# A change to a kernel

A Trainium2 kernel in Tile for eight cores. Each change is traced through the code before it is run; then its result is given, and at the end why.

## The inputs

From the reference program:

~~~python
kernel_name = 'mk_flamingo_gated_d1_seqx_r4_a44805'
~~~

The reference program's inputs, by name, type and shape, before any split over the cores:

~~~text
x: bfloat16 [2, 1024, 256]
ctx_1024: bfloat16 [2, 77, 256]
g_xattn: bfloat16 [1]
g_ffn: bfloat16 [1]
L0_xattn_Wq: bfloat16 [256, 256]
L0_xattn_bq: bfloat16 [256]
L0_xattn_Wk: bfloat16 [256, 256]
L0_xattn_bk: bfloat16 [256]
L0_xattn_Wv: bfloat16 [256, 256]
L0_xattn_bv: bfloat16 [256]
L0_ffn_gamma: bfloat16 [256]
L0_ffn_beta: bfloat16 [256]
L0_ffn_router_w: bfloat16 [8, 256]
L0_ffn_W1: bfloat16 [8, 256, 1024]
L0_ffn_W2: bfloat16 [8, 1024, 256]
~~~

## The kernel

This version passes the check below.

~~~python
import math
from concourse import bass, mybir
from concourse.libnrt import PhysicalAddress
from concourse.masks import make_identity, make_upper_triangular
from concourse.replica_groups import get_dma_mask_from_physical, logical_to_physical_core_id
BF = mybir.dt.bfloat16
F32 = mybir.dt.float32
I32 = mybir.dt.int32
ACT = mybir.ActivationFunctionType
OP = mybir.AluOpType
AX = mybir.AxisListType
EPS = 1e-5
TEMP = 1.5
S = 77
E = 8
C = 128
def input_shard_spec():
    return {"x": (None, ("core_a", "core_b", "hbm"), None)}
def kernel(tc, ins, outs):
    nc = tc.nc
    V, A, T, G = nc.vector, nc.scalar, nc.tensor, nc.gpsimd
    ET = mybir.EngineType
    out = outs[0]
    x, ctx = ins["x"], ins["ctx_1024"]
    def mm(o, l, r, start=True, stop=True):
        return T.matmul(o, lhsT=l, rhs=r, start=start, stop=stop)
    with (
        tc.sbuf_pool(name="const", bufs=1) as cp,
        tc.sbuf_pool(name="wp", bufs=1) as wp,
        tc.sbuf_pool(name="hp", bufs=2) as hp,
        tc.psum_pool(name="pyt", bufs=1) as pyt,
        tc.psum_pool(name="pmm", bufs=2) as pmm,
        tc.manual_schedule(engines={ET.PE, ET.DVE, ET.Activation, ET.Pool, ET.SP}),
    ):
        def ps(shape, dt=F32, name="mm"):
            return pmm.tile(shape, dt, name=name, tag="mm")
        xs = cp.tile([128, 2, 256], BF, name="xs")
        cs = cp.tile([S, 2, 256], BF, name="cs")
        wk = cp.tile([128, 2, 256], BF, name="wk")
        wq = cp.tile([128, 2, 256], BF, name="wq")
        wv = cp.tile([128, 2, 256], BF, name="wv")
        rw = cp.tile([8, 256], BF, name="rw")
        rows = cp.tile([1, 5, 256], BF, name="rows")
        gx = cp.tile([1, 2], BF, name="gx")
        def wload(eng, t, n):
            eng.dma_start(out=t[:], in_=ins[n].rearrange("(k p) f -> p k f", p=128))
        def rload(eng, i, n):
            eng.dma_start(out=rows[:, i, :], in_=ins["L0_" + n][:].unsqueeze(0))
        nhalf = cp.tile([128, 1], F32, name="nhalf")
        V.memset(nhalf[:], -0.5)
        dummy = cp.tile([128, 2], F32, name="dummy")
        nc.sync.dma_start(out=xs[:], in_=x.rearrange("b p d -> p b d"))
        nc.scalar.dma_start(out=cs[:], in_=ctx.rearrange("b s d -> s b d"))
        A.activation(out=dummy[:, 0:1], in_=nhalf[:], func=ACT.Exp)
        wload(nc.sync, wk, "L0_xattn_Wk")
        wload(nc.scalar, wq, "L0_xattn_Wq")
        wload(nc.sync, wv, "L0_xattn_Wv")
        w1, w2 = [], []
        for e in range(E):
            w1.append(cp.tile([128, 2, 1024], BF, name=f"w1_{e}"))
            w2.append(cp.tile([128, 8, 256], BF, name=f"w2_{e}"))
            w1v = ins["L0_ffn_W1"][e].rearrange("(k p) f -> p k f", p=128)
            w2v = ins["L0_ffn_W2"][e].rearrange("(k p) f -> p k f", p=128)
            n = 4 if e < 2 else 1
            for i in range(n):
                c = slice(i * 1024 // n, (i + 1) * 1024 // n)
                nc.sync.dma_start(out=w1[e][:, :, c], in_=w1v[:, :, c])
            for lo, hi in [(2 * i, 2 * i + 2) for i in range(4)] if e < 2 else (
                    ((0, 8),) if e < E - 1 else ((0, 4), (4, 7), (7, 8))):
                nc.sync.dma_start(out=w2[e][:, lo:hi], in_=w2v[:, lo:hi])
        rload(nc.gpsimd, 1, "xattn_bk")
        rload(nc.gpsimd, 0, "xattn_bq")
        ident = cp.tile([128, 128], BF, name="ident")
        make_identity(nc, ident[:])
        nc.gpsimd.dma_start(out=gx[:, 0:1], in_=ins["g_xattn"][:].unsqueeze(0))
        rload(nc.gpsimd, 2, "xattn_bv")
        ones = cp.tile([128, 128], BF, name="ones")
        V.memset(ones[:], 1.0)
        YT = [pyt.tile([128, 2, 256], F32, name=f"YT{i}") for i in range(2)]
        zf = cp.tile([128, 512], BF, name="zf")
        V.memset(zf[:], 0.0)
        def warm(n):
            for i in range(n):
                mm(YT[i % 2][:].rearrange("p a d -> p (a d)"), zf[:, 0:128], zf[:])
        warm(5)
        hs7 = cp.tile([128, 8, 256], BF, name="hs7")
        yw7 = cp.tile([128, 2, 256], BF, name="yw7")
        V.memset(yw7[:], 0.0)
        YTs = cp.tile([128, 2, 768], BF, name="YTs")
        V.memset(YTs[:], 0.0)
        off9 = cp.tile([128, 9], F32, name="off9")
        V.memset(off9[:], 0.0)
        one8 = cp.tile([128, 8], F32, name="one8")
        V.memset(one8[:], 1.0)
        etemp = cp.tile([128, 16], F32, name="etemp")
        V.memset(etemp[:], math.exp(1.0 / TEMP))
        with tc.psum_pool(name="pa", bufs=4) as pap:
            def pa(shape, dt=F32, name="pa"):
                return pap.tile(shape, dt, name=name, tag="pa")
            def transposes(dst, src, b):
                for k in range(2):
                    T.transpose(dst[k][:, b * 128 : (b + 1) * 128], src[b][:, k * 128 : (k + 1) * 128], ident[:])
            def column(o, r):
                for k in range(2):
                    mm(o[:, k : k + 1], rows[:, r, k * 128 : (k + 1) * 128], ones[0:1, 0:1])
            pct = pa([128, 2, 2, S + 1], BF, name="pct")
            for b in range(2):
                for k in range(2):
                    T.transpose(pct[:, k, b, 0:S], cs[:, b, k * 128 : (k + 1) * 128], ident[0:S, 0:S])
            ctxT = wp.tile([128, 2, 2, S], BF, name="ctxT")
            A.copy(out=ctxT[:], in_=pct[:, :, :, 0:S])
            warm(1)
            st = wp.tile([128, 2, 6], F32, name="st")
            mv = wp.tile([128, 2, 2], F32, name="mv")
            rs = wp.tile([128, 2], F32, name="rs")
            xh = [wp.tile([128, 256], BF, name=f"xh{b}") for b in range(2)]
            for b in range(2):
                V.bn_stats(out=st[:, b], in_=xs[:, b])
            for b in range(2):
                V.bn_aggr(out=mv[:, b], in_=st[:, b])
            V.tensor_scalar_add(out=rs[:], in0=mv[:, :, 1], scalar1=EPS)
            G.tensor_tensor(out=rs[:], in0=rs[:], in1=nhalf[:].to_broadcast([128, 2]), op=OP.pow)
            for b in range(2):
                V.tensor_scalar(out=xh[b][:], in0=xs[:, b], scalar1=mv[:, b, 0:1], scalar2=rs[:, b : b + 1],
                                op0=OP.subtract, op1=OP.mult)
            nc.gpsimd.dma_start(out=rw[:], in_=ins["L0_ffn_router_w"][:])
            rload(nc.gpsimd, 3, "ffn_gamma")
            rload(nc.gpsimd, 4, "ffn_beta")
            nc.gpsimd.dma_start(out=gx[:, 1:2], in_=ins["g_ffn"][:].unsqueeze(0))
            upper = cp.tile([128, 128], BF, name="upper")
            make_upper_triangular(nc, upper[:], val=1.0, diag=True)
            iota_i = cp.tile([128, 256], I32, name="iota_i")
            G.iota(iota_i[:], pattern=[[1, 256]], base=1, channel_multiplier=0)
            iota = cp.tile([128, 256], BF, name="iota")
            G.tensor_copy(out=iota[:], in_=iota_i[:])
            G.memset(hs7[:], 0.0)
            pk = [pa([128, 2, S], name=f"pk{j}") for j in range(2)]
            for j in range(2):
                for k in range(2):
                    mm(pk[j][:], wk[:, k, j * 128 : (j + 1) * 128], ctxT[:, k], k == 0, k == 1)
            pcA = pa([128, 5], name="pcA")
            column(pcA[:, 0:2], 1)
            column(pcA[:, 2:4], 0)
            mm(pcA[:, 4:5], ones[0:1, :], gx[:, 0:1])
            pxt = [ps([128, 256], BF, name=f"pxt{k}") for k in range(2)]
            transposes(pxt, xh, 0)
            cA = cp.tile([128, 5], F32, name="cA")
            V.tensor_copy(out=cA[:], in_=pcA[:])
            bk, bq = cA[:, 0:2], cA[:, 2:4]
            tg = cp.tile([128, 2], F32, name="tg")
            bqs = cp.tile([128, 2], F32, name="bqs")
            V.tensor_scalar_mul(out=bqs[:], in0=bq, scalar1=1.0 / 16)
            kT = wp.tile([128, 2, 2, S], BF, name="kT")
            for j in range(2):
                A.activation(out=kT[:, j], in_=pk[j][:], func=ACT.Identity, bias=bk[:, j : j + 1])
            transposes(pxt, xh, 1)
            xT = [wp.tile([128, 256], BF, name=f"xT{k}") for k in range(2)]
            A.copy(out=xT[0][:], in_=pxt[0][:])
            V.tensor_copy(out=xT[1][:], in_=pxt[1][:])
            v = [wp.tile([S, 256], BF, name=f"v{b}") for b in range(2)]
            def values(b):
                pv = pa([S, 256], name=f"pv{b}")
                for k in range(2):
                    mm(pv[:], ctxT[:, k, b, :], wv[:, k, :], k == 0, False)
                mm(pv[:], ones[0:1, 0:S], rows[:, 2, :], False, True)
                A.copy(out=v[b][:], in_=pv[:])
            values(0)
            pq = [ps([128, 256], name=f"pq{j}") for j in range(2)]
            qT = [wp.tile([128, 256], BF, name=f"qT{j}") for j in range(2)]
            for j in range(2):
                for k in range(2):
                    mm(pq[j][:], wq[:, k, j * 128 : (j + 1) * 128], xT[k][:], k == 0, k == 1)
            A.activation(out=qT[0][:], in_=pq[0][:], func=ACT.Identity, bias=bqs[:, 0:1], scale=1.0 / 16)
            V.tensor_scalar(out=qT[1][:], in0=pq[1][:], scalar1=bq[:, 1:2], scalar2=1.0 / 16, op0=OP.add, op1=OP.mult)
            values(1)
            psc = pa([128, 2, S], name="psc")
            for b in range(2):
                for j in range(2):
                    mm(psc[:, b], qT[j][:, b * 128 : (b + 1) * 128], kT[:, j, b, :], j == 0, j == 1)
            warm(2)
            nmx = wp.tile([128, 2], F32, name="nmx")
            V.tensor_reduce(out=nmx[:], in_=psc[:], axis=AX.X, op=OP.max, negate=True)
            P = [wp.tile([128, S], BF, name=f"P{b}") for b in range(2)]
            sm = wp.tile([128, 2], F32, name="sm")
            A.activation(out=tg[:, 0:1], in_=cA[:, 4:5], func=ACT.Tanh)
            for b in range(2):
                A.activation(out=P[b][:], in_=psc[:, b], func=ACT.Exp, bias=nmx[:, b : b + 1],
                             accum_out=sm[:, b : b + 1])
            A.activation(out=dummy[:, 1:2], in_=nhalf[:], func=ACT.Silu)
            PT = [wp.tile([S, 128], BF, name=f"PT{b}") for b in range(2)]
            tr = wp.tile([128, 2], F32, name="tr")
            pav = []
            for b in range(2):
                ppt = pa([S, 128], BF, name=f"ppt{b}")
                T.transpose(ppt[:], P[b][:], ident[:])
                V.tensor_copy(out=PT[b][:], in_=ppt[:])
                if b == 0:
                    V.reciprocal(out=sm[:], in_=sm[:])
            V.tensor_scalar_mul(out=tr[:], in0=sm[:], scalar1=tg[:, 0:1])
            for b in range(2):
                pav.append(ps([128, 256], name=f"pav{b}"))
                mm(pav[b][:], PT[b][:], v[b][:])
            prw = pa([128, 2, 8], BF, name="prw")
            for k in range(2):
                T.transpose(prw[:, k], rw[:, k * 128 : (k + 1) * 128], ident[0:8, 0:8])
            rwT = wp.tile([128, 2, 8], BF, name="rwT")
            A.copy(out=rwT[:], in_=prw[:])
            pcB = pa([128, 5], name="pcB")
            column(pcB[:, 0:2], 3)
            column(pcB[:, 2:4], 4)
            mm(pcB[:, 4:5], ones[0:1, :], gx[:, 1:2])
            cB = cp.tile([128, 5], F32, name="cB")
            A.copy(out=cB[:], in_=pcB[:])
            gam, bet = cB[:, 0:2], cB[:, 2:4]
            rwg = wp.tile([128, 2, 8], BF, name="rwg")
            btb = wp.tile([128, 2, 128], BF, name="btb")
            for k in range(2):
                A.activation(out=rwg[:, k], in_=prw[:, k], func=ACT.Copy, scale=gam[:, k : k + 1])
            for k in range(2):
                A.activation(out=btb[:, k], in_=ones[:], func=ACT.Copy, scale=bet[:, k : k + 1])
            A.activation(out=tg[:, 1:2], in_=cB[:, 4:5], func=ACT.Tanh)
            warm(7)
            x2 = [wp.tile([128, 256], F32, name=f"x2_{b}") for b in range(2)]
            st2 = wp.tile([128, 2, 6], F32, name="st2")
            mv2 = wp.tile([128, 2, 2], F32, name="mv2")
            rr = wp.tile([128, 2], F32, name="rr")
            nm = wp.tile([128, 2], F32, name="nm")
            ry = wp.tile([128, 2], F32, name="ry")
            zc = [wp.tile([128, 256], BF, name=f"zc{b}") for b in range(2)]
            z = [wp.tile([128, 256], BF, name=f"z{b}") for b in range(2)]
            for b in range(2):
                V.scalar_tensor_tensor(out=x2[b][:], in0=pav[b][:], scalar=tr[:, b : b + 1], in1=xs[:, b],
                                       op0=OP.mult, op1=OP.add)
            for b in range(2):
                V.bn_stats(out=st2[:, b], in_=x2[b][:])
            for b in range(2):
                V.bn_aggr(out=mv2[:, b], in_=st2[:, b])
            V.tensor_scalar(out=rr[:], in0=mv2[:, :, 1], scalar1=1.0 + EPS, scalar2=EPS * EPS,
                            op0=OP.mult, op1=OP.add)
            V.tensor_scalar_add(out=ry[:], in0=mv2[:, :, 1], scalar1=EPS)
            G.tensor_tensor(out=rr[:], in0=rr[:], in1=nhalf[:].to_broadcast([128, 2]), op=OP.pow)
            G.tensor_tensor(out=ry[:], in0=ry[:], in1=nhalf[:].to_broadcast([128, 2]), op=OP.pow)
            for b in range(2):
                V.tensor_scalar(out=zc[b][:], in0=x2[b][:], scalar1=mv2[:, b, 0:1], scalar2=None, op0=OP.subtract)
            every0 = cp.tile([128, 7, 256], BF, name="every0")
            pbw = pa([128, 8], name="pbw")
            for k in range(2):
                mm(pbw[:], btb[:, k], rwT[:, k], k == 0, k == 1)
            bw = wp.tile([128, 8], F32, name="bw")
            A.copy(out=bw[:], in_=pbw[:])
            plg = [ps([128, 8], name=f"plg{b}") for b in range(2)]
            zT = [wp.tile([128, 2, 128], BF, name=f"zT{b}") for b in range(2)]
            for b in range(2):
                pzt = pa([128, 2, 128], BF, name="pzt")
                for k in range(2):
                    T.transpose(pzt[:, k], zc[b][:, k * 128 : (k + 1) * 128], ident[:])
                if b == 0:
                    A.copy(out=zT[b][:], in_=pzt[:])
                else:
                    V.tensor_copy(out=zT[b][:], in_=pzt[:])
            warm(1)
            for b in range(2):
                for k in range(2):
                    mm(plg[b][:], zT[b][:, k], rwg[:, k], k == 0, k == 1)
            warm(3)
            V.scalar_tensor_tensor(out=nm[:], in0=mv2[:, :, 0], scalar=-1.0, in1=rr[:], op0=OP.mult, op1=OP.mult)
            for b in range(2):
                A.activation(out=z[b][:], in_=x2[b][:], func=ACT.Identity, scale=rr[:, b : b + 1], bias=nm[:, b : b + 1])
            lg = wp.tile([128, 2, 8], F32, name="lg")
            for b in range(2):
                V.scalar_tensor_tensor(out=lg[:, b], in0=plg[b][:], scalar=rr[:, b : b + 1], in1=bw[:],
                                       op0=OP.mult, op1=OP.add)
            m8 = wp.tile([128, 2, 8], F32, name="m8")
            mask = wp.tile([128, 2, 8], BF, name="mask")
            for b in range(2):
                V.max(out=m8[:, b], in_=lg[:, b])
            V.tensor_tensor(out=mask[:], in0=lg[:], in1=m8[:, :, 1:2].to_broadcast([128, 2, 8]), op=OP.is_ge)
            dl = wp.tile([128, 2, 8], F32, name="dl")
            V.tensor_tensor(out=dl[:], in0=lg[:], in1=m8[:, :, 0:1].to_broadcast([128, 2, 8]), op=OP.subtract)
            ex = wp.tile([128, 2, 8], F32, name="ex")
            G.tensor_tensor(out=ex[:].rearrange("p b e -> p (b e)"), in0=etemp[:],
                            in1=dl[:].rearrange("p b e -> p (b e)"), op=OP.pow)
            prk = ps([128, 2, 8], name="prk")
            mm(prk[:, 0], upper[:], mask[:, 0])
            mm(prk[:, 1], ones[:], mask[:, 0], True, False)
            mm(prk[:, 1], upper[:], mask[:, 1], False, True)
            pcn = pa([128, 8], name="pcn")
            mm(pcn[:], ones[:], mask[:, 0], True, False)
            mm(pcn[:], ones[:], mask[:, 1], False, True)
            warm(1)
            warm(1)
            pos = wp.tile([128, 2, 8], F32, name="pos")
            V.tensor_tensor(out=pos[:], in0=prk[:], in1=mask[:], op=OP.mult)
            cni = wp.tile([1, 8], I32, name="cni")
            V.tensor_scalar_max(out=cni[:], in0=pcn[0:1], scalar1=1.0)
            cnf = wp.tile([128, 8], F32, name="cnf")
            V.tensor_copy(out=cnf[:], in_=pcn[:])
        with tc.psum_pool(name="ph", bufs=2) as php:
            sels, xgs, hss = {}, {}, {}
            def sel_(e, bs=(0, 1)):
                if 0 in bs:
                    sels[e] = [hp.tile([128, 256], BF, name=f"sel{b}", tag=f"sel{b}", bufs=4) for b in range(2)]
                for b in bs:
                    V.tensor_scalar(out=sels[e][b][:], in0=iota[:], scalar1=pos[:, b, e : e + 1],
                                    scalar2=None, op0=OP.is_equal)
            def shaped(ap, r):
                return ap if r is None else ap.shape_from_register(r)
            def gather(e):
                rp, ra, rv = (pregs[e], aregs[9 + e], vregs[e]) if e >= 0 else (None, None, None)
                pg = [ps([128, 256], name=f"pg{k}") for k in range(2)]
                for b in range(2):
                    for k in range(2):
                        mm(shaped(pg[k][:], rp), z[b][:, k * 128 : (k + 1) * 128], shaped(sels[e][b][:], rp),
                           b == 0, b == 1)
                xgs[e] = [hp.tile([128, 256], BF, name=f"xg{k}", tag=f"xg{k}", bufs=3) for k in range(2)]
                A.activation(out=shaped(xgs[e][0][:], ra), in_=shaped(pg[0][:], ra), func=ACT.Identity,
                             scale=gam[:, 0:1], bias=bet[:, 0:1])
                V.tensor_scalar(out=shaped(xgs[e][1][:], rv), in0=shaped(pg[1][:], rv),
                                scalar1=gam[:, 1:2], scalar2=bet[:, 1:2], op0=OP.mult, op1=OP.add)
            def up(e, halves=(0, 1)):
                if 0 in halves:
                    hss[e] = hp.tile([128, 8, 256], BF, name="hs", tag="hs") if e < 7 else hs7
                for f4 in halves:
                    ph = php.tile([128, 4, 256], F32, name="ph", tag="ph")
                    for f in range(4):
                        for k in range(2):
                            c0 = (f4 * 4 + f) * 128
                            mm(ph[:, f].shape_from_register(pregs[e]), w1[e][:, k, c0 : c0 + 128],
                               xgs[e][k][:].shape_from_register(pregs[e]), k == 0, k == 1)
                    A.activation(out=hss[e][:, f4 * 4 : f4 * 4 + 4].shape_from_register(aregs[e]),
                                 in_=ph[:].shape_from_register(aregs[e]), func=ACT.Silu)
            def down(e):
                yt = YT[e % 2]
                for dh in range(2):
                    for f in range(8):
                        mm(yt[:, dh].shape_from_register(pregs[e]), w2[e][:, f, dh * 128 : dh * 128 + 128],
                           hss[e][:, f].shape_from_register(pregs[e]), f == 0, f == 7)
                A.copy(out=YTs[:, :, bass.ds(offs[e], 256)], in_=yt[:])
            why = "counts are clamped to [1, 256], offsets to [0, 512] by the instructions that write them"
            pregs = [T.shape_register(e) for e in range(9)]
            aregs = [A.shape_register(e) for e in range(17)]
            vregs = [V.shape_register(e) for e in range(9)]
            def counts(eng, et, regs, dims):
                one = eng.to_reg(1)
                if dims == 2:
                    c256, c4 = eng.to_reg(256), eng.to_reg(4)
                _, c = nc.values_load_multi_w_load_instructions(
                    cni[0:1, :], engines=[et], min_val=1, max_val=256, skip_runtime_bounds_check_because=why)
                todo = []
                for e in range(8):
                    todo.append((regs[9 + e if dims == 2 else e], [(one, c[e])] + [(one, one)] * 3))
                    if dims == 2:
                        todo.append((regs[e], [(one, c[e]), (c256, c4)] + [(one, one)] * 2))
                for i in range(0, len(todo), 4):
                    eng.move_shape([r for r, _ in todo[i : i + 4]], [d for _, d in todo[i : i + 4]])
            counts(T, ET.PE, pregs, 1)
            counts(A, ET.Activation, aregs, 2)
            sel_(0)
            counts(V, ET.DVE, vregs, 1)
            sel_(1, (0,))
            gather(0)
            sel_(1, (1,))
            V.tensor_tensor_scan(out=off9[:, 1:9], data0=one8[:], data1=cnf[:], initial=0.0,
                                 op0=OP.mult, op1=OP.add)
            sel_(2)
            ov = wp.tile([1, 1], F32, name="ov")
            V.tensor_scalar(out=ov[:], in0=cnf[0:1, 7:8], scalar1=128.0, scalar2=256.0, op0=OP.is_gt, op1=OP.mult)
            up(0, (0,))
            gather(1)
            offi = wp.tile([1, 8], I32, name="offi")
            V.tensor_scalar_min(out=offi[:], in0=off9[0:1, 0:8], scalar1=512.0)
            up(0, (1,))
            sel_(3)
            gp = wp.tile([128, 2, 8], F32, name="gp")
            gm = wp.tile([128, 2, 8], F32, name="gm")
            g2 = wp.tile([128, 2, 2], F32, name="g2")
            se = wp.tile([128, 2], F32, name="se")
            et = wp.tile([128, 2, 2], F32, name="et")
            wt = wp.tile([128, 2, 2], F32, name="wt")
            w7 = wp.tile([128, 2], F32, name="w7")
            junk = wp.tile([128, 4, 7], F32, name="junk")
            nmr = wp.tile([128, 2], F32, name="nmr")
            sw = [wp.tile([128, 512], BF, name=f"sw{b}") for b in range(2)]
            swt = [wp.tile([128, 512], BF, name=f"swt{b}") for b in range(2)]
            sw7 = [wp.tile([128, 256], BF, name=f"sw7{b}") for b in range(2)]
            def scatter_(eng, b, i):
                t = (sw, swt)[i][b]
                for h, g_ in ((0, gm), (1, g2)):
                    eng.tensor_scalar(out=t[:, h * 256 : h * 256 + 256], in0=iota[:], scalar1=g_[:, b, i : i + 1],
                                      scalar2=wt[:, b, i : i + 1], op0=OP.is_equal, op1=OP.mult)
            V.memset(gp[:, :, 7:8], 0.0)
            V.tensor_tensor(out=gp[:, :, 0:7], in0=pos[:, :, 0:7],
                            in1=off9[:, 0:7].unsqueeze(1).to_broadcast([128, 2, 7]), op=OP.add)
            gather(2)
            V.tensor_tensor(out=gp[:, :, 0:7], in0=gp[:, :, 0:7], in1=mask[:, :, 0:7], op=OP.mult)
            ovi = wp.tile([1, 1], I32, name="ovi")
            V.tensor_scalar_max(out=ovi[:], in0=ov[:], scalar1=1.0)
            _, offs = nc.values_load_multi_w_load_instructions(
                offi[0:1, :], engines=[ET.Activation], min_val=0, max_val=512,
                skip_runtime_bounds_check_because=why)
            up(1)
            sel_(4)
            for b in range(2):
                V.max(out=gm[:, b], in_=gp[:, b])
            gather(3)
            V.tensor_scalar_sub(out=g2[:], in0=gm[:, :, 0:2], scalar1=256.0)
            V.reduce_sum(out=se[:], in_=ex[:], axis=AX.X)
            for b in range(2):
                for i in range(2):
                    V.scalar_tensor_tensor(out=junk[:, 2 * b + i], in0=gp[:, b, 0:7], scalar=gm[:, b, i : i + 1],
                                           in1=ex[:, b, 0:7], op0=OP.is_equal, op1=OP.mult,
                                           accum_out=et[:, b, i : i + 1])
            V.reciprocal(out=se[:], in_=se[:])
            down(0)
            up(2)
            sel_(5)
            V.tensor_tensor(out=se[:], in0=se[:], in1=tg[:, 1:2].to_broadcast([128, 2]), op=OP.mult)
            gather(4)
            V.tensor_tensor(out=wt[:], in0=et[:], in1=se[:].unsqueeze(2).to_broadcast([128, 2, 2]), op=OP.mult)
            V.tensor_tensor(out=w7[:], in0=ex[:, :, 7], in1=se[:], op=OP.mult)
            V.tensor_scalar(out=ry[:], in0=ry[:], scalar1=tg[:, 1:2], scalar2=None, op0=OP.mult)
            scatter_(G, 1, 0)
            down(1)
            up(3)
            sel_(6)
            V.tensor_tensor(out=nmr[:], in0=mv2[:, :, 0], in1=ry[:], op=OP.mult)
            V.tensor_scalar_add(out=ry[:], in0=ry[:], scalar1=1.0)
            scatter_(V, 0, 0)
            gather(5)
            down(2)
            up(4)
            sel_(7)
            scatter_(V, 0, 1)
            gather(6)
            V.tensor_tensor(out=sw[0][:], in0=sw[0][:], in1=swt[0][:], op=OP.add)
            scatter_(V, 1, 1)
            base = [wp.tile([128, 256], F32, name=f"base{b}") for b in range(2)]
            for b in range(2):
                G.tensor_scalar(out=base[b][:], in0=x2[b][:], scalar1=ry[:, b : b + 1], scalar2=nmr[:, b : b + 1],
                                op0=OP.mult, op1=OP.subtract)
            every1 = cp.tile([128, 7, 256], BF, name="every1")
            G.memset(every0[:], 0.0)
            G.memset(every1[:], 0.0)
            every = [every0, every1]
            down(3)
            up(5)
            gather(7)
            V.tensor_tensor(out=sw[1][:], in0=sw[1][:], in1=swt[1][:], op=OP.add)
            for b in range(2):
                V.tensor_scalar(out=sw7[b][:], in0=iota[:], scalar1=pos[:, b, 7:8], scalar2=w7[:, b : b + 1],
                                op0=OP.is_equal, op1=OP.mult)
            down(4)
            _, ovs = nc.values_load_multi_w_load_instructions(
                ovi[0:1, :], engines=[ET.PE, ET.DVE], min_val=1, max_val=256,
                skip_runtime_bounds_check_because=why)
            T.move_shape(pregs[8:9], [[(1, ovs[0])]])
            V.move_shape(vregs[8:9], [[(1, ovs[0])]])
            swT = wp.tile([128, 4, 2, 128], BF, name="swT")
            sw7T = wp.tile([128, 2, 2, 128], BF, name="sw7T")
            def fill(n):
                pz = ps([128, 512], name="pz")
                for _ in range(n):
                    mm(pz[:], zf[:, 0:128], zf[:])
            def scatter_T(dst, srcs, c0):
                pst = ps([128, 2, 2, 128], BF, name="pst")
                for i in range(2):
                    for b in range(2):
                        T.transpose(pst[:, i, b], srcs[b][:, c0 + i * 128 : c0 + i * 128 + 128], ident[:])
                V.tensor_copy(out=dst, in_=pst[:])
            scatter_T(swT[:, 0:2], sw, 0)
            down(5)
            scatter_T(swT[:, 2:4], sw, 256)
            up(6)
            scatter_T(sw7T[:], sw7, 0)
            fill(1)
            down(6)
            fill(1)
            Ys = [wp.tile([128, 2, 256], BF, name=f"Ys{h}") for h in range(2)]
            for h in range(2):
                pys = ps([128, 2, 256], BF, name="pys")
                for i in range(2):
                    for dh in range(2):
                        c0 = (2 * h + i) * 128
                        T.transpose(pys[:, i, dh * 128 : dh * 128 + 128], YTs[:, dh, c0 : c0 + 128], ident[:])
                if h == 0:
                    A.copy(out=Ys[h][:], in_=pys[:])
                else:
                    V.tensor_copy(out=Ys[h][:], in_=pys[:])
            fin = wp.tile([128, 2, 256], BF, name="fin")
            up(7)
            accs = [ps([128, 256], name=f"acc{b}") for b in range(2)]
            def combine(b):
                for i in range(4):
                    mm(accs[b][:], swT[:, i, b], Ys[i // 2][:, i % 2], i == 0, False)
            combine(0)
            pY = YT[1]
            pY2 = YT[0]
            for lo, hi in ((0, 4), (4, 7), (7, 8)):
                for f in range(lo, hi):
                    mm(pY[:, 0], hs7[:, f, 0:128], w2[7][:, f], f == 0, f == 7)
                for f in range(lo, hi):
                    mm(pY2[:, 0].shape_from_register(pregs[8]), hs7[:, f, 128:256],
                       w2[7][:, f].shape_from_register(pregs[8]), f == 0, f == 7)
            V.tensor_copy(out=yw7[:, 0], in_=pY[:, 0])
            V.tensor_copy(out=yw7[:, 1].shape_from_register(vregs[8]), in_=pY2[:, 0].shape_from_register(vregs[8]))
            combine(1)
            for b in range(2):
                mm(accs[b][:], sw7T[:, 0, b], yw7[:, 0], False, False)
                mm(accs[b][:].shape_from_register(pregs[8]), sw7T[:, 1, b], yw7[:, 1].shape_from_register(pregs[8]),
                   False, True)
                V.tensor_tensor(out=fin[:, b], in0=accs[b][:], in1=base[b][:], op=OP.add)
            nc.sync.dma_start(out=out[:, 0:128].rearrange("b p d -> p b d"), in_=fin[:])
            with tc.collective(replica_groups=[list(range(8))], shared_outs=[every[0][:], every[1][:]], sems=2) as cc:
                for arm in tc.SwitchCoreId([ET.Pool]):
                    r = arm.logical % 8
                    src = arm.pa.phys
                    node = arm // 128
                    def phys(rank):
                        return logical_to_physical_core_id(arm.logical - r + rank, node)
                    assert phys(r) == src
                    if r == 0:
                        total = sum(get_dma_mask_from_physical(phys(q), src).bit_count() for q in range(1, 8))
                        cc.wait_entry_barrier(synchronizes=[every[0][:], every[1][:]])
                        for b in range(2):
                            cc.wait_inc(cc.sems[b], total, acquire=[every[b][:]])
                    else:
                        to = PhysicalAddress.from_phys(phys(0))
                        for b in range(2):
                            cc.remote_dma(every[b][:, r - 1], fin[:, b], remote_sem=cc.sems[b], pid=to.pnc,
                                          routing_id=to.rid, dma_engine_mask=get_dma_mask_from_physical(src, to.phys))
            for b in range(2):
                nc.sync.dma_start(out=out[b, 128:].rearrange("(r p) d -> p r d", p=128), in_=every[b][:])
~~~

## The check

Each version is built for the chip and then run in the instruction-level simulator with its race detector on. The run must end, and the outputs must be finite and agree with the reference within bounds. A version can fail by a data race, a semaphore race, a deadlock, NaN or inf, wrong values, a read of memory that it has not written, or a refusal by the build. The simulator fills memory that was never written with NaN and refuses most reads of bytes that still belong to an earlier tile. Tile gives a tile its slot at its first write; tiles of one tag take their slots in the order in which the code first writes them, while other ready work may be reordered; a deadlock over slots is found when the kernel is built.

## Change 1, to the kernel above

~~~diff
--- before.py
+++ after.py
@@ -1,4 +1,5 @@
 import math
+from contextlib import ExitStack
 from concourse import bass, mybir
 from concourse.libnrt import PhysicalAddress
 from concourse.masks import make_identity, make_upper_triangular
@@ -13,7 +14,8 @@
 TEMP = 1.5
 S = 77
 E = 8
-C = 128
+COLS = [0, 1, 2, "mine", 3, 4, "other", 5]
+LAST = 7
 def input_shard_spec():
     return {"x": (None, ("core_a", "core_b", "hbm"), None)}
 def kernel(tc, ins, outs):
@@ -30,6 +32,7 @@
         tc.sbuf_pool(name="hp", bufs=2) as hp,
         tc.psum_pool(name="pyt", bufs=1) as pyt,
         tc.psum_pool(name="pmm", bufs=2) as pmm,
+        ExitStack() as stack,
         tc.manual_schedule(engines={ET.PE, ET.DVE, ET.Activation, ET.Pool, ET.SP}),
     ):
         def ps(shape, dt=F32, name="mm"):
@@ -55,12 +58,20 @@
         wload(nc.sync, wk, "L0_xattn_Wk")
         wload(nc.scalar, wq, "L0_xattn_Wq")
         wload(nc.sync, wv, "L0_xattn_Wv")
-        w1, w2 = [], []
+        w1, w2 = {}, {}
         for e in range(E):
-            w1.append(cp.tile([128, 2, 1024], BF, name=f"w1_{e}"))
-            w2.append(cp.tile([128, 8, 256], BF, name=f"w2_{e}"))
-            w1v = ins["L0_ffn_W1"][e].rearrange("(k p) f -> p k f", p=128)
-            w2v = ins["L0_ffn_W2"][e].rearrange("(k p) f -> p k f", p=128)
+            src = COLS[e]
+            if src == "other":
+                continue
+            w1[e] = cp.tile([128, 2, 1024], BF, name=f"w1_{e}")
+            w2[e] = cp.tile([128, 8, 256], BF, name=f"w2_{e}")
+            if src == "mine":
+                src = nc.sync.partition_id() % 2 + 6
+                w1v = ins["L0_ffn_W1"][bass.ds(src, 1)].rearrange("o (k p) f -> p (o k) f", p=128)
+                w2v = ins["L0_ffn_W2"][bass.ds(src, 1)].rearrange("o (k p) f -> p (o k) f", p=128)
+            else:
+                w1v = ins["L0_ffn_W1"][src].rearrange("(k p) f -> p k f", p=128)
+                w2v = ins["L0_ffn_W2"][src].rearrange("(k p) f -> p k f", p=128)
             n = 4 if e < 2 else 1
             for i in range(n):
                 c = slice(i * 1024 // n, (i + 1) * 1024 // n)
@@ -92,6 +103,20 @@
         V.memset(off9[:], 0.0)
         one8 = cp.tile([128, 8], F32, name="one8")
         V.memset(one8[:], 1.0)
+        sendx = cp.tile([128, 2, 264], BF, name="sendx")
+        recvx = cp.tile([128, 2, 264], BF, name="recvx")
+        sendy = cp.tile([128, 2, 256], BF, name="sendy")
+        recvy = cp.tile([128, 2, 256], BF, name="recvy")
+        every0 = cp.tile([128, 7, 256], BF, name="every0")
+        every1 = cp.tile([128, 7, 256], BF, name="every1")
+        every = [every0, every1]
+        V.memset(sendx[:], 0.0)
+        perm = cp.tile([8, 8], BF, name="perm")
+        par = V.partition_id() % 2
+        for c, src in enumerate(COLS):
+            col = (ident[0:8, bass.ds(par + 6, 1)] if src == "mine" else ident[0:8, bass.ds(7 - par, 1)] if src == "other"
+                   else ident[0:8, src : src + 1])
+            V.tensor_copy(out=perm[:, c : c + 1], in_=col)
         etemp = cp.tile([128, 16], F32, name="etemp")
         V.memset(etemp[:], math.exp(1.0 / TEMP))
         with tc.psum_pool(name="pa", bufs=4) as pap:
@@ -134,6 +159,7 @@
             iota = cp.tile([128, 256], BF, name="iota")
             G.tensor_copy(out=iota[:], in_=iota_i[:])
             G.memset(hs7[:], 0.0)
+            G.memset(every0[:], 0.0)
             pk = [pa([128, 2, S], name=f"pk{j}") for j in range(2)]
             for j in range(2):
                 for k in range(2):
@@ -157,6 +183,7 @@
             xT = [wp.tile([128, 256], BF, name=f"xT{k}") for k in range(2)]
             A.copy(out=xT[0][:], in_=pxt[0][:])
             V.tensor_copy(out=xT[1][:], in_=pxt[1][:])
+            V.memset(every1[:], 0.0)
             v = [wp.tile([S, 256], BF, name=f"v{b}") for b in range(2)]
             def values(b):
                 pv = pa([S, 256], name=f"pv{b}")
@@ -173,6 +200,9 @@
             A.activation(out=qT[0][:], in_=pq[0][:], func=ACT.Identity, bias=bqs[:, 0:1], scale=1.0 / 16)
             V.tensor_scalar(out=qT[1][:], in0=pq[1][:], scalar1=bq[:, 1:2], scalar2=1.0 / 16, op0=OP.add, op1=OP.mult)
             values(1)
+            cc = stack.enter_context(tc.collective(
+                replica_groups=[list(range(8))], sems=4,
+                shared_outs=[recvx[:], recvy[:], every0[:], every1[:]]))
             psc = pa([128, 2, S], name="psc")
             for b in range(2):
                 for j in range(2):
@@ -200,9 +230,9 @@
             for b in range(2):
                 pav.append(ps([128, 256], name=f"pav{b}"))
                 mm(pav[b][:], PT[b][:], v[b][:])
-            prw = pa([128, 2, 8], BF, name="prw")
+            prw = pa([128, 2, 8], name="prw")
             for k in range(2):
-                T.transpose(prw[:, k], rw[:, k * 128 : (k + 1) * 128], ident[0:8, 0:8])
+                mm(prw[:, k], rw[:, k * 128 : (k + 1) * 128], perm[:])
             rwT = wp.tile([128, 2, 8], BF, name="rwT")
             A.copy(out=rwT[:], in_=prw[:])
             pcB = pa([128, 5], name="pcB")
@@ -242,7 +272,6 @@
             G.tensor_tensor(out=ry[:], in0=ry[:], in1=nhalf[:].to_broadcast([128, 2]), op=OP.pow)
             for b in range(2):
                 V.tensor_scalar(out=zc[b][:], in0=x2[b][:], scalar1=mv2[:, b, 0:1], scalar2=None, op0=OP.subtract)
-            every0 = cp.tile([128, 7, 256], BF, name="every0")
             pbw = pa([128, 8], name="pbw")
             for k in range(2):
                 mm(pbw[:], btb[:, k], rwT[:, k], k == 0, k == 1)
@@ -295,50 +324,73 @@
             V.tensor_scalar_max(out=cni[:], in0=pcn[0:1], scalar1=1.0)
             cnf = wp.tile([128, 8], F32, name="cnf")
             V.tensor_copy(out=cnf[:], in_=pcn[:])
+        def phys(arm, rank):
+            return logical_to_physical_core_id(arm.logical - arm.logical % 8 + rank, arm // 128)
+        def to_neighbour(dst, src, sem):
+            for arm in tc.SwitchCoreId([ET.Pool]):
+                to = PhysicalAddress.from_phys(phys(arm, (arm.logical % 8) ^ 1))
+                cc.remote_dma(dst, src, remote_sem=sem, pid=to.pnc, routing_id=to.rid,
+                              dma_engine_mask=get_dma_mask_from_physical(arm.pa.phys, to.phys))
+        def from_neighbour(dst, sem):
+            totals = {get_dma_mask_from_physical(q, q ^ 1).bit_count() for q in range(8)}
+            assert len(totals) == 1
+            cc.wait_inc(sem, totals.pop(), acquire=[dst])
         with tc.psum_pool(name="ph", bufs=2) as php:
             sels, xgs, hss = {}, {}, {}
+            OTH = COLS.index("other")
+            MINE = COLS.index("mine")
+            P = 9
+            w1[P], w2[P] = w1[MINE], w2[MINE]
+            xgs[P] = [recvx[:, k, 0:256] for k in range(2)]
             def sel_(e, bs=(0, 1)):
                 if 0 in bs:
                     sels[e] = [hp.tile([128, 256], BF, name=f"sel{b}", tag=f"sel{b}", bufs=4) for b in range(2)]
                 for b in bs:
                     V.tensor_scalar(out=sels[e][b][:], in0=iota[:], scalar1=pos[:, b, e : e + 1],
                                     scalar2=None, op0=OP.is_equal)
-            def shaped(ap, r):
-                return ap if r is None else ap.shape_from_register(r)
             def gather(e):
-                rp, ra, rv = (pregs[e], aregs[9 + e], vregs[e]) if e >= 0 else (None, None, None)
+                rp, ra, rv = pregs[e], aregs[9 + e], vregs[e]
                 pg = [ps([128, 256], name=f"pg{k}") for k in range(2)]
                 for b in range(2):
                     for k in range(2):
-                        mm(shaped(pg[k][:], rp), z[b][:, k * 128 : (k + 1) * 128], shaped(sels[e][b][:], rp),
-                           b == 0, b == 1)
-                xgs[e] = [hp.tile([128, 256], BF, name=f"xg{k}", tag=f"xg{k}", bufs=3) for k in range(2)]
-                A.activation(out=shaped(xgs[e][0][:], ra), in_=shaped(pg[0][:], ra), func=ACT.Identity,
-                             scale=gam[:, 0:1], bias=bet[:, 0:1])
-                V.tensor_scalar(out=shaped(xgs[e][1][:], rv), in0=shaped(pg[1][:], rv),
+                        mm(pg[k][:].shape_from_register(rp), z[b][:, k * 128 : (k + 1) * 128],
+                           sels[e][b][:].shape_from_register(rp), b == 0, b == 1)
+                if e == OTH:
+                    xgs[e] = [sendx[:, k, 0:256] for k in range(2)]
+                else:
+                    xgs[e] = [hp.tile([128, 256], BF, name=f"xg{k}", tag=f"xg{k}", bufs=3)[:] for k in range(2)]
+                A.activation(out=xgs[e][0].shape_from_register(ra), in_=pg[0][:].shape_from_register(ra),
+                             func=ACT.Identity, scale=gam[:, 0:1], bias=bet[:, 0:1])
+                V.tensor_scalar(out=xgs[e][1].shape_from_register(rv), in0=pg[1][:].shape_from_register(rv),
                                 scalar1=gam[:, 1:2], scalar2=bet[:, 1:2], op0=OP.mult, op1=OP.add)
             def up(e, halves=(0, 1)):
+                rp, ra = pregs[e], aregs[e if e < 9 else 17]
                 if 0 in halves:
-                    hss[e] = hp.tile([128, 8, 256], BF, name="hs", tag="hs") if e < 7 else hs7
+                    hss[e] = hp.tile([128, 8, 256], BF, name="hs", tag="hs") if e != LAST else hs7
                 for f4 in halves:
                     ph = php.tile([128, 4, 256], F32, name="ph", tag="ph")
                     for f in range(4):
                         for k in range(2):
                             c0 = (f4 * 4 + f) * 128
-                            mm(ph[:, f].shape_from_register(pregs[e]), w1[e][:, k, c0 : c0 + 128],
-                               xgs[e][k][:].shape_from_register(pregs[e]), k == 0, k == 1)
-                    A.activation(out=hss[e][:, f4 * 4 : f4 * 4 + 4].shape_from_register(aregs[e]),
-                                 in_=ph[:].shape_from_register(aregs[e]), func=ACT.Silu)
+                            mm(ph[:, f].shape_from_register(rp), w1[e][:, k, c0 : c0 + 128],
+                               xgs[e][k].shape_from_register(rp), k == 0, k == 1)
+                    A.activation(out=hss[e][:, f4 * 4 : f4 * 4 + 4].shape_from_register(ra),
+                                 in_=ph[:].shape_from_register(ra), func=ACT.Silu)
+            turn = [0]
             def down(e):
-                yt = YT[e % 2]
+                yt = YT[turn[0] % 2]
+                turn[0] += 1
                 for dh in range(2):
                     for f in range(8):
                         mm(yt[:, dh].shape_from_register(pregs[e]), w2[e][:, f, dh * 128 : dh * 128 + 128],
                            hss[e][:, f].shape_from_register(pregs[e]), f == 0, f == 7)
-                A.copy(out=YTs[:, :, bass.ds(offs[e], 256)], in_=yt[:])
+                if e == P:
+                    A.copy(out=sendy[:], in_=yt[:])
+                else:
+                    A.copy(out=YTs[:, :, bass.ds(offs[e], 256)], in_=yt[:])
             why = "counts are clamped to [1, 256], offsets to [0, 512] by the instructions that write them"
-            pregs = [T.shape_register(e) for e in range(9)]
-            aregs = [A.shape_register(e) for e in range(17)]
+            pregs = [T.shape_register(e) for e in range(10)]
+            aregs = [A.shape_register(e) for e in range(18)]
             vregs = [V.shape_register(e) for e in range(9)]
             def counts(eng, et, regs, dims):
                 one = eng.to_reg(1)
@@ -357,16 +409,19 @@
             counts(A, ET.Activation, aregs, 2)
             sel_(0)
             counts(V, ET.DVE, vregs, 1)
-            sel_(1, (0,))
+            sel_(OTH)
             gather(0)
-            sel_(1, (1,))
+            V.tensor_scalar_max(out=sendx[:, 0, 256:257], in0=cnf[:, OTH : OTH + 1], scalar1=1.0)
+            sel_(1)
+            gather(OTH)
+            to_neighbour(recvx[:], sendx[:], cc.sems[0])
             V.tensor_tensor_scan(out=off9[:, 1:9], data0=one8[:], data1=cnf[:], initial=0.0,
                                  op0=OP.mult, op1=OP.add)
+            up(0, (0,))
+            gather(1)
             sel_(2)
             ov = wp.tile([1, 1], F32, name="ov")
             V.tensor_scalar(out=ov[:], in0=cnf[0:1, 7:8], scalar1=128.0, scalar2=256.0, op0=OP.is_gt, op1=OP.mult)
-            up(0, (0,))
-            gather(1)
             offi = wp.tile([1, 8], I32, name="offi")
             V.tensor_scalar_min(out=offi[:], in0=off9[0:1, 0:8], scalar1=512.0)
             up(0, (1,))
@@ -399,6 +454,7 @@
                 offi[0:1, :], engines=[ET.Activation], min_val=0, max_val=512,
                 skip_runtime_bounds_check_because=why)
             up(1)
+            from_neighbour(recvx[:], cc.sems[0])
             sel_(4)
             for b in range(2):
                 V.max(out=gm[:, b], in_=gp[:, b])
@@ -411,8 +467,16 @@
                                            in1=ex[:, b, 0:7], op0=OP.is_equal, op1=OP.mult,
                                            accum_out=et[:, b, i : i + 1])
             V.reciprocal(out=se[:], in_=se[:])
+            cnp = wp.tile([1, 1], I32, name="cnp")
+            V.tensor_scalar(out=cnp[:], in0=recvx[0:1, 0, 256:257], scalar1=1.0, scalar2=256.0, op0=OP.max, op1=OP.min)
             down(0)
             up(2)
+            _, cp2 = nc.values_load_multi_w_load_instructions(
+                cnp[0:1, :], engines=[ET.PE, ET.Activation], min_val=1, max_val=256,
+                skip_runtime_bounds_check_because=why)
+            T.move_shape(pregs[9:10], [[(T.to_reg(1), cp2[0])] + [(T.to_reg(1), T.to_reg(1))] * 3])
+            A.move_shape(aregs[17:18], [[(A.to_reg(1), cp2[0]), (A.to_reg(256), A.to_reg(4))]
+                                        + [(A.to_reg(1), A.to_reg(1))] * 2])
             sel_(5)
             V.tensor_tensor(out=se[:], in0=se[:], in1=tg[:, 1:2].to_broadcast([128, 2]), op=OP.mult)
             gather(4)
@@ -422,34 +486,29 @@
             scatter_(G, 1, 0)
             down(1)
             up(3)
-            sel_(6)
             V.tensor_tensor(out=nmr[:], in0=mv2[:, :, 0], in1=ry[:], op=OP.mult)
             V.tensor_scalar_add(out=ry[:], in0=ry[:], scalar1=1.0)
+            sel_(7)
             scatter_(V, 0, 0)
             gather(5)
             down(2)
-            up(4)
-            sel_(7)
+            up(P)
             scatter_(V, 0, 1)
-            gather(6)
+            gather(7)
+            down(3)
             V.tensor_tensor(out=sw[0][:], in0=sw[0][:], in1=swt[0][:], op=OP.add)
             scatter_(V, 1, 1)
+            down(P)
+            to_neighbour(recvy[:], sendy[:], cc.sems[1])
             base = [wp.tile([128, 256], F32, name=f"base{b}") for b in range(2)]
             for b in range(2):
                 G.tensor_scalar(out=base[b][:], in0=x2[b][:], scalar1=ry[:, b : b + 1], scalar2=nmr[:, b : b + 1],
                                 op0=OP.mult, op1=OP.subtract)
-            every1 = cp.tile([128, 7, 256], BF, name="every1")
-            G.memset(every0[:], 0.0)
-            G.memset(every1[:], 0.0)
-            every = [every0, every1]
-            down(3)
-            up(5)
-            gather(7)
+            up(4)
             V.tensor_tensor(out=sw[1][:], in0=sw[1][:], in1=swt[1][:], op=OP.add)
             for b in range(2):
                 V.tensor_scalar(out=sw7[b][:], in0=iota[:], scalar1=pos[:, b, 7:8], scalar2=w7[:, b : b + 1],
                                 op0=OP.is_equal, op1=OP.mult)
-            down(4)
             _, ovs = nc.values_load_multi_w_load_instructions(
                 ovi[0:1, :], engines=[ET.PE, ET.DVE], min_val=1, max_val=256,
                 skip_runtime_bounds_check_because=why)
@@ -468,12 +527,13 @@
                         T.transpose(pst[:, i, b], srcs[b][:, c0 + i * 128 : c0 + i * 128 + 128], ident[:])
                 V.tensor_copy(out=dst, in_=pst[:])
             scatter_T(swT[:, 0:2], sw, 0)
+            down(4)
+            up(5)
+            scatter_T(swT[:, 2:4], sw, 256)
+            from_neighbour(recvy[:], cc.sems[1])
             down(5)
-            scatter_T(swT[:, 2:4], sw, 256)
-            up(6)
+            A.copy(out=YTs[:, :, bass.ds(offs[OTH], 256)], in_=recvy[:])
             scatter_T(sw7T[:], sw7, 0)
-            fill(1)
-            down(6)
             fill(1)
             Ys = [wp.tile([128, 2, 256], BF, name=f"Ys{h}") for h in range(2)]
             for h in range(2):
@@ -510,23 +570,18 @@
                    False, True)
                 V.tensor_tensor(out=fin[:, b], in0=accs[b][:], in1=base[b][:], op=OP.add)
             nc.sync.dma_start(out=out[:, 0:128].rearrange("b p d -> p b d"), in_=fin[:])
-            with tc.collective(replica_groups=[list(range(8))], shared_outs=[every[0][:], every[1][:]], sems=2) as cc:
-                for arm in tc.SwitchCoreId([ET.Pool]):
-                    r = arm.logical % 8
-                    src = arm.pa.phys
-                    node = arm // 128
-                    def phys(rank):
-                        return logical_to_physical_core_id(arm.logical - r + rank, node)
-                    assert phys(r) == src
-                    if r == 0:
-                        total = sum(get_dma_mask_from_physical(phys(q), src).bit_count() for q in range(1, 8))
-                        cc.wait_entry_barrier(synchronizes=[every[0][:], every[1][:]])
-                        for b in range(2):
-                            cc.wait_inc(cc.sems[b], total, acquire=[every[b][:]])
-                    else:
-                        to = PhysicalAddress.from_phys(phys(0))
-                        for b in range(2):
-                            cc.remote_dma(every[b][:, r - 1], fin[:, b], remote_sem=cc.sems[b], pid=to.pnc,
-                                          routing_id=to.rid, dma_engine_mask=get_dma_mask_from_physical(src, to.phys))
+            for arm in tc.SwitchCoreId([ET.Pool]):
+                r = arm.logical % 8
+                src = arm.pa.phys
+                assert phys(arm, r) == src
+                if r == 0:
+                    total = sum(get_dma_mask_from_physical(phys(arm, q), src).bit_count() for q in range(1, 8))
+                    for b in range(2):
+                        cc.wait_inc(cc.sems[2 + b], total, acquire=[every[b][:]])
+                else:
+                    to = PhysicalAddress.from_phys(phys(arm, 0))
+                    for b in range(2):
+                        cc.remote_dma(every[b][:, r - 1], fin[:, b], remote_sem=cc.sems[2 + b], pid=to.pnc,
+                                      routing_id=to.rid, dma_engine_mask=get_dma_mask_from_physical(src, to.phys))
             for b in range(2):
                 nc.sync.dma_start(out=out[b, 128:].rearrange("(r p) d -> p r d", p=128), in_=every[b][:])
~~~

### Trace

1. Hunks in order.
- `ExitStack` import. `C` becomes `COLS` and `LAST`, and `stack` joins the `with` list before `manual_schedule`.
- `w1`/`w2` become dicts without column 6; column 3 loads expert `partition_id % 2 + 6`.
- New const tiles `sendx`, `recvx`, `sendy`, `recvy`, `perm`; `every0`/`every1` move up, memset by Pool and DVE.
- The collective opens early with four semaphores.
- `prw` becomes F32, fed by a matmul with `perm`.
- New `phys`, `to_neighbour`, `from_neighbour`; `gather`, `up`, `down` rewritten with `P = 9`, `turn`, and extra shape registers.
- The loop is reordered; column 6 is sent out and column P computed for the neighbour. The tail loses its own collective and `wait_entry_barrier`.

2. Router columns. `perm[:, c]` is `ident[0:8, src]`, and `mm(prw[:, k], rw[:, k*128...], perm[:])` gives [128, 8] with column c = row `src` of `rw`. On an even core the columns are experts 0,1,2,6,3,4,7,5; on an odd core 0,1,2,7,3,4,6,5. Each is a permutation, and weights load through the same `COLS`. `ident` is made on Pool earlier in the code and Tile orders the reads; all eight columns of `perm` are written. The two halves of `prw` share a bank, each with start: the PSUM page of the Trainium skill says `first_mm` clears bits and not data, and neither half accumulates afterwards. Labels agree.

3. Is the neighbour's expert the right one? Even core: other = 7, sent to `r ^ 1`, odd, whose mine is 0+1+6 = 7. Odd core: other = 7-1 = 6, sent to an even core holding 6. Yes. For column 3, `rearrange("o (k p) f -> p (o k) f")` with o = 1 gives [128, 2, 1024] and [128, 8, 256], the shapes of the tiles.

4. Is any new byte read unwritten? `V.memset(sendx[:], 0.0)` covers all 264 columns. `gather(6)` fills a count of columns in each half through `aregs[15]` and `vregs[6]`, both set by `counts`; column 256 takes max(count, 1), at most 256, exact in bf16. The whole `sendx[:]` goes to the whole `recvx[:]`, so `recvx[0:1, 0, 256:257]` is defined after the wait. `sendy` is written whole from `yt[:]`; its columns past the count hold warm-up zeros or earlier finite results. `recvy` is whole too. Closed.

5. Register indices: `pregs` has 10 and `pregs[9]` is set from `cp2`; `aregs` has 18, `gather` reaches 9+7 = 16, and `up(P)` uses 17, set as [(1, n), (256, 4), 1, 1], the form of `counts`. `up(P)` comes after these moves. The rebinding of the softmax list `P` to 9 follows its last use. `LAST` keeps `hs7` for column 7.

6. Slots of `hs`, two: up 0→A, 1→B, 2→A after `down(0)`, 3→B after `down(1)`, P→A after `down(2)`, 4→B after `down(3)`, 5→A after `down(P)`. Each reuse follows its reader in PE order. `xg`, three: gathers 0,1,2, then 3 reuses 0 after `up(0)`, 4 reuses 1 after `up(1)`, 5 reuses 2 after `up(2)`, 7 reuses 3 after `up(3)`. `sel`, four: 0,6,1,2, then 3 after `gather(0)`, 4 after `gather(6)`, 5 after `gather(1)`, 7 after `gather(2)`. No slot cycle. PSUM stays at 2 + 2 + 4 banks in the late phase. SBUF loses 8192 bytes of expert weights and gains about 4 KiB of exchange buffers.

7. Does the order of YTs writes still cover the junk columns? Each copy writes 256 columns from `offs[e]`, and the next expert overwrites the excess. The ACT order is 0,1,2,3, then `sendy`, 4, 5, and last `recvy` at `offs[6]`: ascending as before. The largest end is 512 + 256 = 768. `turn` gives YT 0,1,0,1,0,1,0; tail uses of YT[0] and YT[1] follow those copies under tile dependencies. Values stand.

8. Do cores wait in a ring? Pool order is send x, wait x, `scatter_(G, 1, 0)`, send y, `base`, wait y, final send. Of this core's own work, send x needs `gather(6)` and the write of column 256, placed before any wait for a neighbour's data. DVE's `cnp` waits for x; PE and ACT then load it. Send y needs `down(P)`, which needs only the received x plus local work; `sw[0]`, `sw[1]` need a Pool scatter issued before send y. Wait y is needed by the `recvy` copy on ACT, after `down(5)`; the neighbour's send y does not depend on it. No cycle.

9. Semaphores: `sems[0]` gets one transfer of x and `sems[1]` one of y per core; `sems[2]` and `sems[3]` get seven senders on rank 0. No wait mixes two streams. The x and y total is the mask's bit count over physical pairs `q ^ 1`, asserted uniform, while senders use the mask between physical images of logical neighbours. Could these differ? The mapping's definition is not printed; the Trainium skill does not say how masks vary across it. This is a residual risk only.

10. The removed `wait_entry_barrier` was on rank 0, which sent nothing in the old collective. Now every rank sends x inside the collective. Could a peer write `every` before its zero memset? Both memsets precede the collective's entry and are in `shared_outs`; the remote writes of `fin` come after the exchange, and no local write of `every`, `recvx` or `recvy` follows entry. The receiver reads are behind `acquire=[recvx]`, `acquire=[recvy]` and `acquire=[every[b]]`. Nonzero ranks read only their own zeros.

11. `stack` precedes `manual_schedule`, so the collective closes after the manual schedule ends and after the `pa` and `ph` pools close. Its shared tiles live in `cp`, which closes later still. The last DMAs from `every` now run inside the collective, but rank 0's acquire orders them. What exit emits is not printed, so nothing is decided there.

12. Forecast: no fault follows from the printed lines. The riskiest new access is the remote write of `recvx` and its read by PE and DVE, closed by `cc.wait_inc(sem, totals.pop(), acquire=[dst])` with one transfer per semaphore. Remaining doubt lies in the collective's early opening and the mask total. The version is expected to pass.

Verdict before the run: it passes the check (chance of passing: 75 in 100).

### Result

The version passed the check.

## Why change 1 passed

A near version failed with a data race:

~~~text
concourse.bass_interp.WorkerRaceCondition: Worker process crashed during simulation: 1 (exit code 1)
Worker 1 raised bass_rust.RaceCondition: Multi-core race on every1_206: prior op issued by core 0, current op issued by core 6 (detected on core 0)
WRITE(every1_206) without proper synchronization with prior op WRITE(every1_206) which is core 0 DVE instruction #28, but this WRITE is only synchronized with core 0 DVE instructions through #22.
Prior Instruction I-293 : DVE Memset wait:S[DMAHOSTGEN0_88]>=16 out=[dt.uint32@every1_206_set:[[896, 128], [1, 896]]] mode=Const constant=0  update:S[DVE_88]++1 layer=timed_kernel
[cut]
~~~

From that version to this one:

~~~diff
--- before.py
+++ after.py
@@ -161,7 +161,4 @@
             G.memset(hs7[:], 0.0)
             G.memset(every0[:], 0.0)
-            cc = stack.enter_context(tc.collective(
-                replica_groups=[list(range(8))], sems=4,
-                shared_outs=[recvx[:], recvy[:], every0[:], every1[:]]))
             pk = [pa([128, 2, S], name=f"pk{j}") for j in range(2)]
             for j in range(2):
@@ -204,4 +201,7 @@
             V.tensor_scalar(out=qT[1][:], in0=pq[1][:], scalar1=bq[:, 1:2], scalar2=1.0 / 16, op0=OP.add, op1=OP.mult)
             values(1)
+            cc = stack.enter_context(tc.collective(
+                replica_groups=[list(range(8))], sems=4,
+                shared_outs=[recvx[:], recvy[:], every0[:], every1[:]]))
             psc = pa([128, 2, S], name="psc")
             for b in range(2):
~~~

The fragile place is the landing buffer `every1`: core 0 clears it with `V.memset(every1[:], 0.0)`, and the peers later overwrite it by `cc.remote_dma(every[b][:, r - 1], fin[:, b], remote_sem=cc.sems[2 + b], ...)`. Core 6 exchanges only with core 7 before that, so nothing on core 0 orders core 6's write except what core 0 published when the collective was entered.

This version opens the collective, with `every1[:]` in `shared_outs`, after `values(1)`, below that memset in the code. The near version opened it right after `G.memset(every0[:], 0.0)`, above the DVE memset. Its message fits: core 6's WRITE of `every1_206` is ordered only behind core 0's DVE instructions "through #22", while I-293, the Memset of that buffer, is DVE instruction #28. `every0`, cleared before the entry in both versions, is not named.

The rule comes from the message and the differing lines: entry covers earlier local accesses of a shared buffer, and a clear issued afterwards is unordered with a remote write unless something else, such as an earlier send to that peer, orders the two. In the kernel before the change both memsets also stood ahead of `tc.collective`.

Reads on core 0 are held by `acquire=[every[b][:]]`; each slot carries one stream: x, y, or seven peers' halves.

On a chip. No chip run of this version is shown, and a pass in the simulator leaves that open.

The trace in hindsight. The forecast was right, and step 10 decided it: "Both memsets precede the collective's entry and are in `shared_outs`". The near version's race shows that exactly this order matters.

Step 8 is false where it has Pool order include "wait x" and "wait y". By default `cc.wait_inc` executes nothing and holds no engine; later accesses to `recvx`, `recvy` or `every[b]` wait. It is also false that `sw[0]` needs a Pool scatter: `scatter_(G, 1, 0)` writes only `sw[1]`, and `sw[0]` is written on DVE by `scatter_(V, 0, 0)`. The absence of a ring stands all the same.

The SBUF sum in step 6 is right: 4096 + 4096 = 8192 bytes of weights go, and 1056 + 1056 + 1024 + 1024 = 4160 plus the small `perm` and `cnp` come.

Steps 9 and 11 left the mask mapping and the collective's exit open; the pass settles both for this check.

To carry over. When a collective is opened earlier, check that every local write of each buffer in its `shared_outs`, clears included, stands before the entry on each engine that makes one.
